# LSTM over four sequences, added to its input as a residual

A Trainium2 kernel in raw Bass, and a series of changes to it. Each change is traced through the code, then its result is given.

The 512 time steps are cut into 64 chunks of 8; a chunk of `x` is 32 rows of (step, sequence), spread with its features over four groups of 32 partitions. The sync engine loads weights and chunks and stores results, the vector engine reorders the weights once, and the tensor engine multiplies the next chunk by `wx` into `x_acc`, from which `make_x_part` adds the bias. For each step the tensor engine adds the products of the hidden state and `wh` to the four `gates` banks, which `inject` has filled with `x_part` through an identity matmul. The vector engine transposes each bank into `turned`, the scalar engine takes tanh (sigmoids are written as tanh of half the argument), and a scan forms the new cell state. Semaphores order every crossing between engines, and most of them count steps or chunks.

## The reference

~~~python
import numpy as np
import jax
import jax.numpy as jnp
def _softmax(x, axis=-1):
    return jax.nn.softmax(x, axis=axis)
def _gelu(x):
    return jax.nn.gelu(x, approximate=True)
def _silu(x):
    return jax.nn.silu(x)
def _sigmoid(x):
    return jax.nn.sigmoid(x)
def _layernorm(x, axis=-1, eps=1e-05):
    m = jnp.mean(x, axis=axis, keepdims=True)
    v = jnp.var(x, axis=axis, keepdims=True)
    return (x - m) / jnp.sqrt(v + eps)
def _scatter_add(tgt, idx, src, axis=0):
    return tgt.at[idx].add(src)
def _segment_sum(src, seg, n):
    return jax.ops.segment_sum(src, seg, n)
kernel_name = 'mk_cond_resid_d1_seqx_r4_6d75ab'
def setup_inputs(seed: int=0):
    np.random.seed(seed)
    _w = jnp.asarray
    def _rec_inputs():
        import jax
        import jax.numpy as jnp
        _rk = jax.random.key(seed)
        x = -0.000125 + 0.9999 * jax.random.normal(jax.random.fold_in(_rk, 1), (4, 512, 256), jnp.float32)
        _lenS = 512 - jax.random.randint(jax.random.fold_in(_rk, 7), (4,), 0, max(1, 512 // 4) + 1, jnp.int32)
        _lenS2 = 512 - jax.random.randint(jax.random.fold_in(_rk, 8), (4,), 0, max(1, 512 // 4) + 1, jnp.int32)
        cond_1024 = -0.00493535 + 1.00056 * jax.random.normal(jax.random.fold_in(_rk, 11), (4, 256), jnp.float32)
        return (x, cond_1024)
    x, cond_1024 = _rec_inputs()
    def _L0_cond_setup():
        import jax, jax.numpy as jnp
        import numpy as np
        D = 256
        H = 256
        N = 64
        T = 128
        def _lstm(x, h0, Wx, Wh, b):
            xW = jnp.einsum('ntd,dk->tnk', x, Wx) + b
            c0 = jnp.zeros_like(h0)
            Hdim = h0.shape[1]
            def step(carry, xw_t):
                prev_h, prev_c = carry
                a = xw_t + prev_h @ Wh
                i = jax.nn.sigmoid(a[:, 0:Hdim])
                f = jax.nn.sigmoid(a[:, Hdim:2 * Hdim])
                o = jax.nn.sigmoid(a[:, 2 * Hdim:3 * Hdim])
                g = jnp.tanh(a[:, 3 * Hdim:4 * Hdim])
                next_c = f * prev_c + i * g
                next_h = o * jnp.tanh(next_c)
                return ((next_h, next_c), next_h)
            _, hs = jax.lax.scan(step, (h0, c0), xW)
            return jnp.transpose(hs, (1, 0, 2))
        key = jax.random.key(seed)
        k1, k2, k3, k4 = jax.random.split(key, 4)
        x = jax.random.normal(k1, (N, T, D), dtype=jnp.float32)
        h0 = jax.random.normal(k2, (N, H), dtype=jnp.float32)
        Wx = jax.random.normal(k3, (D, 4 * H), dtype=jnp.float32) / np.sqrt(D)
        Wh = jax.random.normal(k4, (H, 4 * H), dtype=jnp.float32) / np.sqrt(H)
        b = jnp.zeros((4 * H,), dtype=jnp.float32)
        return {'x': x, 'h0': h0, 'Wx': Wx, 'Wh': Wh, 'b': b}
    _L0_cond_all = _L0_cond_setup()
    _L0_cond_in = {k: v for k, v in _L0_cond_all.items() if k in ('Wx', 'Wh', 'b')}
    del _L0_cond_all
    return {'x': x, 'cond_1024': cond_1024, 'L0_cond_Wx': _L0_cond_in['Wx'], 'L0_cond_Wh': _L0_cond_in['Wh'], 'L0_cond_b': _L0_cond_in['b']}
def reference(x, cond_1024, L0_cond_Wx, L0_cond_Wh, L0_cond_b):
    import jax
    import jax.numpy as jnp
    def _L0_cond_ref(x, h0, Wx, Wh, b):
        import jax, jax.numpy as jnp
        import numpy as np
        D = 256
        H = 256
        N = 64
        T = 128
        def _lstm(x, h0, Wx, Wh, b):
            xW = jnp.einsum('ntd,dk->tnk', x, Wx) + b
            c0 = jnp.zeros_like(h0)
            Hdim = h0.shape[1]
            def step(carry, xw_t):
                prev_h, prev_c = carry
                a = xw_t + prev_h @ Wh
                i = jax.nn.sigmoid(a[:, 0:Hdim])
                f = jax.nn.sigmoid(a[:, Hdim:2 * Hdim])
                o = jax.nn.sigmoid(a[:, 2 * Hdim:3 * Hdim])
                g = jnp.tanh(a[:, 3 * Hdim:4 * Hdim])
                next_c = f * prev_c + i * g
                next_h = o * jnp.tanh(next_c)
                return ((next_h, next_c), next_h)
            _, hs = jax.lax.scan(step, (h0, c0), xW)
            return jnp.transpose(hs, (1, 0, 2))
        return _lstm(x, h0, Wx, Wh, b)
    x = x + _L0_cond_ref(x, cond_1024, L0_cond_Wx, L0_cond_Wh, L0_cond_b)
    return x
_drawn_inputs = setup_inputs
def setup_inputs(seed=0):
    import zlib
    import numpy as np
    out = dict(_drawn_inputs(seed))
    spreads = {'L0_cond_b': (0.0, 0.1)}
    factors = {}
    for name, (base, spread) in spreads.items():
        noise = np.random.default_rng([zlib.crc32(name.encode()), seed]).standard_normal(out[name].shape)
        drawn = base * np.exp(spread * noise) if base else spread * noise
        out[name] = jnp.asarray(drawn.astype(out[name].dtype))
    for name, factor in factors.items():
        out[name] = (out[name] * factor).astype(out[name].dtype)
    return out
~~~

## The kernel

This version passes the check below.

~~~python
import concourse.bass as bass
from concourse import mybir
from contextlib import ExitStack
def lstm_residual_kernel(nc: bass.Bass, x: bass.AP, cond: bass.AP, w_x: bass.AP, w_h: bass.AP, bias: bass.AP,
                         out: bass.AP):
    f32 = mybir.dt.float32
    ACT = mybir.ActivationFunctionType
    ALU = mybir.AluOpType
    N, T, D = x.shape
    Q, M, R = 4, 2, 32
    QD = M * R
    STEPS = R // N
    I, F, O, G = range(4)
    NG = w_h.shape[1] // D
    W = M * R
    BF, BA, BB, BO = range(4)
    BANKS = (BF, BA, BB, BO)
    GC = len(BANKS) * W
    AB = (BA, BB)
    CHUNKS = T // STEPS
    DMA = 16
    K = 3
    WIN = R + N
    PIECES = [(b, slice(c * GC // 2, (c + 1) * GC // 2)) for b in range(M) for c in range(2)]
    FIRST_PIECE_AT = 3
    ctx = ExitStack()
    with ctx:
        def sb(name, shape):
            return ctx.enter_context(nc.sbuf_tensor(name, shape, f32))
        def ps(name, shape):
            return ctx.enter_context(nc.psum_tensor(name, shape, f32))
        def sem(name):
            return ctx.enter_context(nc.semaphore(name))
        wx_raw = sb("wx_raw", [128, M, NG * D])
        wh_raw = sb("wh_raw", [128, M, NG * D])
        wx = sb("wx", [128, M, Q, GC])
        wh = sb("wh", [128, M, Q, GC])
        bias_raw = sb("bias_raw", [128, NG, QD])
        bias_rows = sb("bias_rows", [128, GC])
        ident = sb("ident", [128, 128])
        h0_rows = sb("h0_rows", [128, QD])
        table_probe = sb("table_probe", [128, 2])
        h0_units = sb("h0_units", [128, QD])
        x_next = sb("x_next", [128, QD])
        x_units = sb("x_units", [128, QD])
        x_here = sb("x_here", [128, QD])
        x_part = sb("x_part", [128, GC])
        tanh_f = sb("tanh_f", [128, M, N])
        tanh_o = sb("tanh_o", [128, M, N])
        half_d = sb("half_d", [128, M, N])
        scan_both = sb("scan_both", [128, M, 2 * K * N])
        scan_in = [scan_both[:, m, :] for m in range(M)]
        cell = sb("cell", [128, M, N, K])
        h_pad = sb("h_pad", [128, M, (STEPS + 1) * WIN])
        h_rows = sb("h_rows", [128, QD])
        y_rows = sb("y_rows", [128, QD])
        gates = [ps(f"gates{k}", [128, 512]) for k in BANKS]
        x_acc = ps("x_acc", [128, 512])
        turned_bank = [ps(f"turned_bank{k}", [128, 512]) for k in range(3)]
        turned = [turned_bank[k][:, 0:W] for k in (0, 1, 2)] + [turned_bank[0][:, W:2 * W]]
        tanh_c = [turned_bank[AB[m]][:, W:W + N] for m in range(M)]
        wx_loaded = [sem(f"wx_loaded{b}") for b in range(M)]
        wh_loaded = [sem(f"wh_loaded{b}") for b in range(M)]
        bias_loaded = sem("bias_loaded")
        h0_loaded = sem("h0_loaded")
        zeroed = sem("zeroed")
        ident_zeroed = sem("ident_zeroed")
        ident_made = sem("ident_made")
        wx_made = sem("wx_made")
        wh_made = sem("wh_made")
        bias_made = sem("bias_made")
        h0_turned = sem("h0_turned")
        x_next_loaded = sem("x_next_loaded")
        x_turned = sem("x_turned")
        x_here_loaded = sem("x_here_loaded")
        x_acc_done = sem("x_acc_done")
        x_part_made = sem("x_part_made")
        h_turned_back = sem("h_turned_back")
        y_made = sem("y_made")
        y_stored = sem("y_stored")
        gates_done = [sem(f"gates_done{k}") for k in BANKS]
        gates_turned = [sem(f"gates_turned{k}") for k in BANKS]
        tanh_f_done = sem("tanh_f_done")
        tanh_ig_done = [sem(f"tanh_ig_done{m}") for m in range(M)]
        kept_done = sem("kept_done")
        forgotten = sem("forgotten")
        cell_done = [sem(f"cell_done{m}") for m in range(M)]
        tanh_done = [sem(f"tanh_done{m}") for m in range(M)]
        h_done = [sem(f"h_done{m}") for m in range(M)]
        block = ctx.enter_context(nc.Block())
        def columns_of(k):
            return slice(k * W, (k + 1) * W)
        def h_at(m, t):
            at = (t % STEPS + 1) * WIN
            return h_pad[:, m, at:at + N]
        def h_stationary(m, t):
            start = STEPS * WIN if t == 0 else t * R
            return h_pad[:, m, start:start + R]
        def x_quadrant(ap, t0, q):
            return ap[:, bass.ds(t0, STEPS), q * QD:(q + 1) * QD].rearrange("n t c -> t n c")
        @block.sync
        def _(sp):
            def load_weights(raw, w, loaded):
                for b in range(M):
                    sp.dma_start(raw[:, b, :],
                                 w.rearrange("(q b r) c -> b q r c", q=Q, b=M)[b]).then_inc(loaded[b], DMA)
            load_weights(wx_raw, w_x, wx_loaded)
            for q in range(Q):
                sp.dma_start(x_next[q * R:(q + 1) * R, :], x_quadrant(x, 0, q)).then_inc(x_next_loaded, DMA)
            load_weights(wh_raw, w_h, wh_loaded)
            def load_next(chunk):
                sp.wait_ge(x_turned, chunk)
                for q in range(Q):
                    sp.dma_start(x_next[q * R:(q + 1) * R, :],
                                 x_quadrant(x, chunk * STEPS, q)).then_inc(x_next_loaded, DMA)
            def load_here(chunk):
                for q in range(Q):
                    sp.dma_start(x_here[q * R:(q + 1) * R, :],
                                 x_quadrant(x, chunk * STEPS, q)).then_inc(x_here_loaded, DMA)
            def store(chunk):
                sp.wait_ge(y_made, chunk + 1)
                for q in range(Q):
                    sp.dma_start(x_quadrant(out, chunk * STEPS, q),
                                 y_rows[q * R:(q + 1) * R, :]).then_inc(y_stored, DMA)
                sp.wait_ge(y_stored, (chunk + 1) * (Q * DMA))
            load_next(1)
            load_here(0)
            with sp.Fori(0, CHUNKS - 2) as k:
                load_next(k + 2)
                store(k)
                load_here(k + 1)
            store(CHUNKS - 2)
            load_here(CHUNKS - 1)
            store(CHUNKS - 1)
        @block.gpsimd
        def _(pool):
            nc.gpsimd.memset(ident[:], 0.0).then_inc(ident_zeroed, 1)
            pool.wait_ge(ident_zeroed, 1)
            nc.gpsimd.affine_select(out=ident[:], in_=ident[:], compare_op=ALU.not_equal, fill=1.0, base=0,
                                    pattern=[[-1, 128]], channel_multiplier=1).then_inc(ident_made, 1)
        @block.scalar
        def _(act):
            for q in range(Q):
                act.dma_start(bias_raw[q * R:(q + 1) * R, :, :],
                              bias.rearrange("(g q c) -> q g c", g=NG, q=Q)[q:q + 1, :, :].broadcast_to(
                                  [R, NG, QD])).then_inc(bias_loaded, DMA)
            act.wait_ge(zeroed, 1)
            for q in range(Q):
                act.dma_start(h0_rows[q * R:q * R + N, :], cond[:, q * QD:(q + 1) * QD]).then_inc(h0_loaded, DMA)
            nc.scalar.activation(table_probe[:, 1:2], table_probe[:, 0:1], ACT.Tanh)
            act.wait_ge(zeroed, 2)
            def of_step(k, t):
                return turned[k].rearrange("p (g c) -> p g c", g=M)[:, :, t * N:(t + 1) * N]
            with act.Fori(0, T, STEPS) as t0:
                for t in range(STEPS):
                    now = t0 + (t + 1)
                    act.wait_ge(gates_turned[BF], now)
                    nc.scalar.activation(tanh_f[:], of_step(BF, t), ACT.Tanh).then_inc(tanh_f_done, 1)
                    for m in range(M):
                        act.wait_ge(gates_turned[AB[m]], now)
                        gap = K * N - 1
                        at = K - 1
                        ig = scan_in[m][:, at:at + 2 * gap].rearrange("p (g c) -> p g c", g=2)[:, :, 0:K * (N - 1) + 1:K]
                        nc.scalar.activation(ig, of_step(AB[m], t), ACT.Tanh).then_inc(tanh_ig_done[m], 1)
                    act.wait_ge(gates_turned[BO], now)
                    nc.scalar.activation(tanh_o[:], of_step(BO, t), ACT.Tanh)
                    for m in range(M):
                        act.wait_ge(cell_done[m], now)
                        nc.scalar.activation(tanh_c[m], cell[:, m, :, K - 1], ACT.Tanh, scale=0.5).then_inc(tanh_done[m], 1)
                    nc.scalar.activation(half_d[:], cell[:, :, :, K - 1], ACT.Copy, scale=0.5).then_inc(kept_done, 1)
        @block.vector
        def _(dve):
            def permute(made, raw, factor):
                nc.vector.tensor_scalar(made[:, :, columns_of(BF)], raw[:, F, :, :], 0.5 * factor, None, ALU.mult)
                pairs = made[:, :, BA * W:(BB + 1) * W].rearrange("p q (m g r) -> p q m g r", m=M, g=2)
                for place, (gate, half) in enumerate(((G, 1.0), (I, 0.5))):
                    nc.vector.tensor_scalar(pairs[:, :, :, place, :], raw[:, gate, :, :].rearrange("p q (m r) -> p q m r", m=M),
                                            half * factor, None, ALU.mult)
                return nc.vector.tensor_scalar(made[:, :, columns_of(BO)], raw[:, O, :, :], 0.5 * factor, None, ALU.mult)
            def permute_matrix(made, raw, b, factor, loaded):
                dve.wait_ge(loaded[b], DMA)
                return permute(made[:, b, :, :], raw[:, b, :].rearrange("p (g q c) -> p g q c", g=NG, q=Q), factor)
            def make_x_part(chunk):
                dve.wait_ge(x_acc_done, chunk + 1)
                nc.vector.tensor_tensor(x_part[:], x_acc[:, 0:GC], bias_rows[:], ALU.add).then_inc(x_part_made, 1)
            nc.vector.memset(table_probe[:], 0.0)
            nc.vector.memset(h0_rows[:], 0.0).then_inc(zeroed, 1)
            nc.vector.memset(half_d[:], 0.0)
            for m in range(M):
                nc.vector.memset(scan_in[m][:, 0:K * N:K], 0.0)
                nc.vector.memset(scan_in[m][:, 1:K * N:K], 1.0)
                nc.vector.memset(scan_in[m][:, K * N:2 * K * N:K], 1.0)
            nc.vector.memset(h_pad[:], 0.0).then_inc(zeroed, 1)
            for b in range(M):
                permute_matrix(wx, wx_raw, b, 1.0, wx_loaded).then_inc(wx_made, 1)
            dve.wait_ge(x_next_loaded, Q * DMA)
            nc.vector.transpose(x_units[:], x_next[:]).then_inc(x_turned, 1)
            dve.wait_ge(bias_loaded, Q * DMA)
            permute(bias_rows[:].rearrange("p (q c) -> p q c", q=1),
                    bias_raw[:].rearrange("p g (q c) -> p g q c", q=1), 1.0).then_inc(bias_made, 1)
            permute_matrix(wh, wh_raw, 0, 0.5, wh_loaded).then_inc(wh_made, 1)
            dve.wait_ge(bias_made, 1)
            make_x_part(0)
            permute_matrix(wh, wh_raw, 1, 0.5, wh_loaded).then_inc(wh_made, 1)
            dve.wait_ge(h0_loaded, Q * DMA)
            nc.vector.transpose(h0_units[:], h0_rows[:]).then_inc(h0_turned, 1)
            dve.wait_ge(h0_turned, 1)
            for m in range(M):
                nc.vector.tensor_scalar(h_at(m, -1), h0_units[:, m * R:m * R + N],
                                        2.0, None, ALU.mult).then_inc(h_done[m], 1)
            def turn_back(chunk):
                for m in range(M):
                    dve.wait_ge(h_done[m], chunk * STEPS + (STEPS + 1))
                nc.vector.transpose(h_rows[:], h_pad[:, :, WIN:].rearrange("p m (t c) -> p m t c", c=WIN)[:, :, :, 0:N]
                                    ).then_inc(h_turned_back, 1)
            def residual(chunk):
                dve.wait_ge(h_turned_back, chunk + 1)
                dve.wait_ge(x_here_loaded, (chunk + 1) * (Q * DMA))
                nc.vector.scalar_tensor_tensor(out=y_rows[:], in0=h_rows[:], scalar=0.5, in1=x_here[:],
                                               op0=ALU.mult, op1=ALU.add).then_inc(y_made, 1)
            def step(chunk, t, first, ahead):
                now = chunk * STEPS + (t + 1)
                if not first and t == 0:
                    turn_back(chunk - 1)
                if not first and t == 1:
                    residual(chunk - 1)
                if ahead and t == 2:
                    dve.wait_ge(x_next_loaded, (chunk + 2) * (Q * DMA))
                    nc.vector.transpose(x_units[:], x_next[:]).then_inc(x_turned, 1)
                if ahead and t == STEPS - 1:
                    make_x_part(chunk + 1)
                def turn(k):
                    dve.wait_ge(gates_done[k], now)
                    nc.vector.transpose(turned[k], gates[k][:, 0:W]).then_inc(gates_turned[k], 1)
                def forget():
                    dve.wait_ge(tanh_f_done, now)
                    nc.vector.scalar_tensor_tensor(out=scan_both[:, :, K * N + K - 1:2 * K * N:K], in0=tanh_f[:], scalar=1.0,
                                                   in1=half_d[:], op0=ALU.add, op1=ALU.mult).then_inc(forgotten, 1)
                def update(m):
                    dve.wait_ge(tanh_ig_done[m], now)
                    dve.wait_ge(forgotten, now)
                    nc.vector.tensor_tensor_scan(cell[:, m, :, :].rearrange("p n k -> p (n k)"), scan_in[m][:, 0:K * N],
                                                 scan_in[m][:, K * N:2 * K * N], 0.0, ALU.mult,
                                                 ALU.add).then_inc(cell_done[m], 1)
                def hidden(m):
                    dve.wait_ge(tanh_done[m], now)
                    nc.vector.scalar_tensor_tensor(out=h_at(m, t), in0=tanh_o[:, m, :], scalar=1.0,
                                                   in1=tanh_c[m], op0=ALU.add,
                                                   op1=ALU.mult).then_inc(h_done[m], 1)
                turn(BF)
                turn(BA)
                turn(BB)
                forget()
                turn(BO)
                update(0)
                update(1)
                hidden(0)
                hidden(1)
            for t in range(STEPS):
                step(0, t, True, True)
            with dve.Fori(1, CHUNKS - 1) as k:
                for t in range(STEPS):
                    step(k, t, False, True)
            for t in range(STEPS):
                step(CHUNKS - 1, t, False, False)
            turn_back(CHUNKS - 1)
            residual(CHUNKS - 1)
        @block.tensor
        def _(pe):
            def x_product(b, columns, chunk):
                opens = (b, columns) == PIECES[0]
                if opens:
                    pe.wait_ge(x_turned, chunk + 1)
                for q in range(Q):
                    last = nc.tensor.matmul(x_acc[q * R:(q + 1) * R, columns], x_units[:, b * R:(b + 1) * R],
                                            wx[:, b, q, columns], start=opens, stop=b == M - 1,
                                            tile_position=(0, q * R), skip_group_check=True)
                if (b, columns) == PIECES[-1]:
                    last.then_inc(x_acc_done, 1)
            def inject(k):
                for q in range(Q):
                    nc.tensor.matmul(gates[k][q * R:(q + 1) * R, 0:W], ident[:, q * R:(q + 1) * R],
                                     x_part[:, columns_of(k)], start=True, stop=False,
                                     tile_position=(0, q * R), skip_group_check=True)
            def step(chunk, t, ahead):
                now = chunk * STEPS + (t + 1)
                def recur(b, k):
                    for q in range(Q):
                        last = nc.tensor.matmul(gates[k][q * R:(q + 1) * R, 0:W], h_stationary(b, t),
                                                wh[:, b, q, columns_of(k)], start=False, stop=b == M - 1,
                                                tile_position=(0, q * R), skip_group_check=True)
                    return last
                pe.wait_ge(h_done[0], now)
                recur(0, BF)
                pe.wait_ge(h_done[1], now)
                recur(1, BF).then_inc(gates_done[BF], 1)
                for k in (BA, BB, BO):
                    recur(0, k)
                    recur(1, k).then_inc(gates_done[k], 1)
                if t == STEPS - 1 and ahead:
                    pe.wait_ge(x_part_made, chunk + 2)
                    for k in BANKS:
                        pe.wait_ge(gates_turned[k], now)
                        inject(k)
                if ahead and 0 <= t - FIRST_PIECE_AT < len(PIECES):
                    x_product(*PIECES[t - FIRST_PIECE_AT], chunk + 1)
            pe.wait_ge(wx_made, M)
            for piece in PIECES:
                x_product(*piece, 0)
            pe.wait_ge(ident_made, 1)
            pe.wait_ge(zeroed, 2)
            pe.wait_ge(x_part_made, 1)
            for k in BANKS:
                inject(k)
            pe.wait_ge(wh_made, M)
            with pe.Fori(0, CHUNKS - 1) as k:
                for t in range(STEPS):
                    step(k, t, True)
            for t in range(STEPS):
                step(CHUNKS - 1, t, False)
_INS = ['x', 'cond_1024', 'L0_cond_Wx', 'L0_cond_Wh', 'L0_cond_b']
def kernel(**inputs):
    import numpy as _np
    import concourse.bacc as _bacc
    from concourse import mybir as _mybir
    from concourse.bass_utils import run_bass_kernel_spmd as _run
    nc = _bacc.Bacc("TRN2", target_bir_lowering=False, num_devices=1)
    arrays, args = {}, []
    for name in _INS:
        a = _np.ascontiguousarray(inputs[name])
        arrays[f"in_{name}_dram"] = a
        args.append(nc.dram_tensor(f"in_{name}_dram", a.shape, _mybir.dt.from_np(a.dtype), kind="ExternalInput").ap())
    shape = inputs["x"].shape
    args.append(nc.dram_tensor("out_dram", shape, _mybir.dt.float32, kind="ExternalOutput").ap())
    lstm_residual_kernel(nc, *args)
    r = _run(nc, [arrays], core_ids=[0])
    return r.results[0]["out_dram"]
~~~

## The check

Each version is built for the chip and then run in the instruction-level simulator with its race detector on. The run must end, and the outputs must be finite and agree with the reference within bounds. A version can fail by a data race (a PSUM bank conflict among them), a semaphore race, a deadlock, NaN or inf, wrong values, a read of memory that it has not written, or a refusal by the build. The simulator fills memory that was never written with NaN and refuses most reads of bytes that still belong to an earlier tile.

## Change 1, to the kernel above

~~~diff
--- before.py
+++ after.py
@@ -102,8 +102,9 @@
         def _(sp):
             def load_weights(raw, w, loaded):
                 for b in range(M):
-                    sp.dma_start(raw[:, b, :],
-                                 w.rearrange("(q b r) c -> b q r c", q=Q, b=M)[b]).then_inc(loaded[b], DMA)
+                    for q in range(Q):
+                        at = q * QD + b * R
+                        sp.dma_start(raw[q * R:(q + 1) * R, b, :], w[at:at + R, :]).then_inc(loaded[b], DMA)
             load_weights(wx_raw, w_x, wx_loaded)
             for q in range(Q):
                 sp.dma_start(x_next[q * R:(q + 1) * R, :], x_quadrant(x, 0, q)).then_inc(x_next_loaded, DMA)
@@ -178,7 +179,7 @@
                                             half * factor, None, ALU.mult)
                 return nc.vector.tensor_scalar(made[:, :, columns_of(BO)], raw[:, O, :, :], 0.5 * factor, None, ALU.mult)
             def permute_matrix(made, raw, b, factor, loaded):
-                dve.wait_ge(loaded[b], DMA)
+                dve.wait_ge(loaded[b], Q * DMA)
                 return permute(made[:, b, :, :], raw[:, b, :].rearrange("p (g q c) -> p g q c", g=NG, q=Q), factor)
             def make_x_part(chunk):
                 dve.wait_ge(x_acc_done, chunk + 1)
~~~

The single weight load per block in `load_weights` becomes four loads of `R` rows each, and the wait in `permute_matrix` rises from `DMA` to `Q * DMA`. Two things are to be checked: whether each slice `w[at:at + R, :]` lands on the partitions that the rearranged load filled, and whether `loaded[b]` at `Q * DMA` means that all four transfers of block `b` have landed.

The pattern `"(q b r) c -> b q r c"` takes row `q * 64 + b * 32 + r` of the weight and places it on partition `q * 32 + r` of `raw[:, b, :]`. In the new loop `at = q * QD + b * R` equals `q * 64 + b * 32`, and `w[at:at + R, :]` is 32 rows of 1024 columns sent to partitions `q * R` to `q * R + 31`. For `q` from 0 to 3 the slices cover the 128 partitions once, and every row keeps its partition.

Each of the four transfers adds 16 to `loaded[b]`, which therefore ends at 64, and `Q * DMA` is 64. `wx_loaded` and `wh_loaded` hold one semaphore per block, so a semaphore counts only its own block's four transfers. Since 64 is their whole sum, `dve.wait_ge(loaded[b], Q * DMA)` cannot pass while any transfer still owes an increment.

The four `tensor_scalar` instructions of `permute` follow that wait and read complete data. `wx_made` and `wh_made` each still reach 2, the `M` for which the tensor engine waits.

Verdict: it passes the check.

Result: the version passed the check.

## Change 2, to the kernel above

~~~diff
--- before.py
+++ after.py
@@ -178,7 +178,7 @@
                                             half * factor, None, ALU.mult)
                 return nc.vector.tensor_scalar(made[:, :, columns_of(BO)], raw[:, O, :, :], 0.5 * factor, None, ALU.mult)
             def permute_matrix(made, raw, b, factor, loaded):
-                dve.wait_ge(loaded[b], DMA)
+                dve.wait_ge(loaded[b], Q * DMA)
                 return permute(made[:, b, :, :], raw[:, b, :].rearrange("p (g q c) -> p g q c", g=NG, q=Q), factor)
             def make_x_part(chunk):
                 dve.wait_ge(x_acc_done, chunk + 1)
~~~

The wait on `loaded[b]` in `permute_matrix` rises from `DMA` to `Q * DMA`, and `load_weights` stays as it was. Two things are to be checked: whether the transfers that `load_weights` issues bring each `loaded[b]` to `Q * DMA`, and whether `wx_made` and `wh_made` still reach the `M` for which the tensor engine waits.

For each `b`, `load_weights` issues one `sp.dma_start(raw[:, b, :], ...)` that ends in `.then_inc(loaded[b], DMA)`, which is 16. It is called once for `wx_raw` and once for `wh_raw`, and each call has its own two semaphores. Every `loaded[b]` therefore ends at 16, while `dve.wait_ge(loaded[b], Q * DMA)` asks for 64.

The vector engine meets this wait first in `permute_matrix(wx, wx_raw, 0, 1.0, wx_loaded)` and stops there, 48 short. The first increment of `wx_made` sits on the last instruction of that `permute`, so `wx_made` stays at 0 and `pe.wait_ge(wx_made, M)`, which needs 2, stops the tensor engine. `wh_made` stays at 0 too.

The first `x_turned` increment comes later in the vector block, so the sync engine, with all its weight loads already issued, stops in `load_next(1)` at `sp.wait_ge(x_turned, chunk)`. The scalar engine passes both `zeroed` waits and stops at `gates_turned[BF]` for 1, which `turn(BF)` on the stopped vector engine would supply. All four wait for good.

Verdict: it deadlocks.

Result: the version deadlocked.

~~~text
DeadlockException: Deadlock detected!
simulate(): machine quiescent with 24 timeline(s) still parked — deadlock:
  core 0 I-1567: parked on SemWait { wait: SyncWait { sync_type: semaphore, id: 96, ant_name: Some("barrier_Pool_Activation_PE_DVE_SP_gather"), wait_mode: sem_ge_imm, wait_value: Some(4), wait_reg: None }, receive_overhead_ns: 8 }
  core 0 I-195: parked on SemWait { wait: SyncWait { sync_type: semaphore, id: 125, ant_name: Some("gates_turned0"), wait_mode: sem_ge_reg, wait_value: None, wait_reg: Some("Activation_tmp_192") }, receive_overhead_ns: 8 }
  core 0 I-197: parked on DeviceAcquire { device: Engine { engine: Activation, component: WAIT_STAGE }, role: OTHER, parts: DeviceParts { mask: 65535, mode: 0 } }
[cut]
~~~

## Change 3, on top of change 1

~~~diff
--- before.py
+++ after.py
@@ -52,6 +52,7 @@
         scan_in = [scan_both[:, m, :] for m in range(M)]
         cell = sb("cell", [128, M, N, K])
         h_pad = sb("h_pad", [128, M, (STEPS + 1) * WIN])
+        zeros = sb("zeros", [128, R])
         h_rows = sb("h_rows", [128, QD])
         y_rows = sb("y_rows", [128, QD])
         gates = [ps(f"gates{k}", [128, 512]) for k in BANKS]
@@ -187,6 +188,8 @@
             nc.vector.memset(table_probe[:], 0.0)
             nc.vector.memset(h0_rows[:], 0.0).then_inc(zeroed, 1)
             nc.vector.memset(half_d[:], 0.0)
+            nc.vector.memset(zeros[:], 0.0)
+            nc.vector.memset(x_acc[:], 0.0)
             for m in range(M):
                 nc.vector.memset(scan_in[m][:, 0:K * N:K], 0.0)
                 nc.vector.memset(scan_in[m][:, 1:K * N:K], 1.0)
@@ -283,6 +286,9 @@
                     nc.tensor.matmul(gates[k][q * R:(q + 1) * R, 0:W], ident[:, q * R:(q + 1) * R],
                                      x_part[:, columns_of(k)], start=True, stop=False,
                                      tile_position=(0, q * R), skip_group_check=True)
+            def keep_busy():
+                nc.tensor.matmul(x_acc[0:R, GC:2 * GC], zeros[:], wh[:, 0, 0, :], start=False, stop=True,
+                                 tile_position=(0, 0), skip_group_check=True)
             def step(chunk, t, ahead):
                 now = chunk * STEPS + (t + 1)
                 def recur(b, k):
@@ -298,6 +304,8 @@
                 for k in (BA, BB, BO):
                     recur(0, k)
                     recur(1, k).then_inc(gates_done[k], 1)
+                if t < STEPS - 1 or not ahead:
+                    keep_busy()
                 if t == STEPS - 1 and ahead:
                     pe.wait_ge(x_part_made, chunk + 2)
                     for k in BANKS:
~~~

Buffer `zeros` is added, `zeros` and `x_acc` are cleared, and `keep_busy` multiplies `zeros` into spare columns of `x_acc` in every step but the last of each chunk that has a successor. Two things are to be checked: whether both memsets finish before the tensor engine touches `zeros` or `x_acc`, and whether no `keep_busy` write can overlap the read of `x_acc` in `make_x_part`.

The memsets of `zeros` and `x_acc` stand on the vector queue ahead of the `h_pad` memset, which brings `zeroed` to 2, and ahead of both `wx_made` increments. That queue is strict FIFO according to the Trainium skill (PSUM — Partial Sum Buffer). The first `x_product` write of `x_acc` follows `pe.wait_ge(wx_made, M)`, and the first `keep_busy` also follows `pe.wait_ge(zeroed, 2)` and `pe.wait_ge(wh_made, M)`. Both buffers, and `wh`, are ready by then.

`make_x_part(chunk + 1)` waits for `x_acc_done` at `chunk + 2`, which the last piece raises in step `t` = 6, after that step's `keep_busy`. The same page says that matmuls complete in program order, so this `keep_busy` has ended. Step 7 with `ahead` true has none, and it then waits for `x_part_made` at `chunk + 2`. The next `keep_busy` comes after that wait, hence after the read. The read in `make_x_part(0)` is over once `pe.wait_ge(x_part_made, 1)` has passed, ahead of the first step. In the last chunk every step has one, and `x_part_made` has already reached 64.

The product is zero and lies in columns 256 to 511, outside `x_acc[:, 0:GC]`.

Verdict: it passes the check.

Result: the version passed the check.

## Change 4, on top of change 1

~~~diff
--- before.py
+++ after.py
@@ -179,7 +179,7 @@
                                             half * factor, None, ALU.mult)
                 return nc.vector.tensor_scalar(made[:, :, columns_of(BO)], raw[:, O, :, :], 0.5 * factor, None, ALU.mult)
             def permute_matrix(made, raw, b, factor, loaded):
-                dve.wait_ge(loaded[b], Q * DMA)
+                dve.wait_ge(loaded[b], DMA)
                 return permute(made[:, b, :, :], raw[:, b, :].rearrange("p (g q c) -> p g q c", g=NG, q=Q), factor)
             def make_x_part(chunk):
                 dve.wait_ge(x_acc_done, chunk + 1)
~~~

The wait on `loaded[b]` in `permute_matrix` drops from `Q * DMA` to `DMA`, while `load_weights` keeps issuing four transfers per block. Two things are to be checked: whether `loaded[b]` at `DMA` means that all four quadrants of the block have landed, and whether some other wait orders every write of `wx_raw` and `wh_raw` before `permute` reads it.

In the version it starts from, the loop over `q` issues four transfers per block, each ending in `.then_inc(loaded[b], DMA)`, so `loaded[b]` climbs to 64. The wait now asks for 16. A transfer of 32 rows runs on 16 DMA engines, each of which posts one increment when its own share lands; the Trainium skill (DMA: Bandwidth & Descriptors) says that with several transfers in flight on one semaphore an intermediate value does not tell which bytes have landed. Sixteen counts can come from any of the four quadrants, or be four from each.

The first such wait is in `permute_matrix(wx, wx_raw, 0, 1.0, wx_loaded)`, on `wx_loaded[0]`. Ahead of it the vector block has only memsets, so this wait alone orders the loads of block 0 of `wx_raw` before `permute`, which reads `raw[:, 0, :]` on all 128 partitions. Ahead of the `wh` blocks stand waits on `x_next_loaded`, `bias_loaded` and `x_acc_done`, which count other transfers and products.

The wait at `wx_loaded[0]` can be met by different transfers, and `permute` may read partitions that have not arrived. It is a semaphore race.

Verdict: it fails with a semaphore race.

Result: the version failed with a semaphore race.

~~~text
SemaphoreRace: DVE (I-339) waits for semaphore $100 wx_loaded0 >= 16, which can be met by SP (I-52) (incremented it to 16) and also by SP (I-53) (incremented it to 32): on hardware the wait may pass after either.
~~~

## Change 5, on top of change 3

~~~diff
--- before.py
+++ after.py
@@ -103,9 +103,8 @@
         def _(sp):
             def load_weights(raw, w, loaded):
                 for b in range(M):
-                    for q in range(Q):
-                        at = q * QD + b * R
-                        sp.dma_start(raw[q * R:(q + 1) * R, b, :], w[at:at + R, :]).then_inc(loaded[b], DMA)
+                    sp.dma_start(raw[:, b, :],
+                                 w.rearrange("(q b r) c -> b q r c", q=Q, b=M)[b]).then_inc(loaded[b], DMA)
             load_weights(wx_raw, w_x, wx_loaded)
             for q in range(Q):
                 sp.dma_start(x_next[q * R:(q + 1) * R, :], x_quadrant(x, 0, q)).then_inc(x_next_loaded, DMA)
@@ -311,8 +310,10 @@
                     for k in BANKS:
                         pe.wait_ge(gates_turned[k], now)
                         inject(k)
+                    keep_busy()
                 if ahead and 0 <= t - FIRST_PIECE_AT < len(PIECES):
                     x_product(*PIECES[t - FIRST_PIECE_AT], chunk + 1)
+            pe.wait_ge(zeroed, 2)
             pe.wait_ge(wx_made, M)
             for piece in PIECES:
                 x_product(*piece, 0)
~~~

Each weight block is loaded by one rearranged transfer again, `keep_busy` also runs after the `inject` calls, and the tensor engine waits on `zeroed` before `wx_made`. Two things are to be checked: whether the added `keep_busy` writes `x_acc` only after `make_x_part` has read it, and whether each `loaded[b]` reaches the count for which `permute_matrix` waits.

The added `keep_busy` follows `pe.wait_ge(x_part_made, chunk + 2)` and the four `inject` calls. `make_x_part(chunk + 1)` raises `x_part_made` to that count on the instruction that reads `x_acc`, so the read is over, and the first place holds. The added `pe.wait_ge(zeroed, 2)` is met by the vector engine's opening memsets.

`load_weights` now issues one transfer per block with `.then_inc(loaded[b], DMA)`, so each `loaded[b]` ends at 16. In the version it starts from, `permute_matrix` holds `dve.wait_ge(loaded[b], Q * DMA)`, which asks for 64, and the diff leaves that line alone.

The vector engine stops at `wx_loaded[0]`, 48 short, in its first `permute_matrix`. `wx_made` stays at 0, so the tensor engine passes `zeroed` and stops at `pe.wait_ge(wx_made, M)`. `x_turned` stays at 0, so the sync engine stops in `load_next(1)` with every weight transfer already issued. The scalar engine stops at `gates_turned[BF]`, due from the vector engine. None of the four can move: a deadlock.

Verdict: it deadlocks.

Result: the version deadlocked.

~~~text
DeadlockException: Deadlock detected!
simulate(): machine quiescent with 24 timeline(s) still parked — deadlock:
  core 0 I-1586: parked on SemWait { wait: SyncWait { sync_type: semaphore, id: 96, ant_name: Some("barrier_Pool_Activation_PE_DVE_SP_gather"), wait_mode: sem_ge_imm, wait_value: Some(4), wait_reg: None }, receive_overhead_ns: 8 }
  core 0 I-195: parked on SemWait { wait: SyncWait { sync_type: semaphore, id: 125, ant_name: Some("gates_turned0"), wait_mode: sem_ge_reg, wait_value: None, wait_reg: Some("Activation_tmp_192") }, receive_overhead_ns: 8 }
  core 0 I-197: parked on DeviceAcquire { device: Engine { engine: Activation, component: WAIT_STAGE }, role: OTHER, parts: DeviceParts { mask: 65535, mode: 0 } }
[cut]
~~~

## Change 6, on top of change 1

~~~diff
--- before.py
+++ after.py
@@ -52,6 +52,7 @@
         scan_in = [scan_both[:, m, :] for m in range(M)]
         cell = sb("cell", [128, M, N, K])
         h_pad = sb("h_pad", [128, M, (STEPS + 1) * WIN])
+        zeros = sb("zeros", [128, R])
         h_rows = sb("h_rows", [128, QD])
         y_rows = sb("y_rows", [128, QD])
         gates = [ps(f"gates{k}", [128, 512]) for k in BANKS]
@@ -298,6 +299,8 @@
                 for k in (BA, BB, BO):
                     recur(0, k)
                     recur(1, k).then_inc(gates_done[k], 1)
+                nc.tensor.matmul(x_acc[0:R, GC:2 * GC], zeros[:],
+                                 wh[:, 0, 0, :], start=False, stop=True, tile_position=(0, 0), skip_group_check=True)
                 if t == STEPS - 1 and ahead:
                     pe.wait_ge(x_part_made, chunk + 2)
                     for k in BANKS:
@@ -305,6 +308,7 @@
                         inject(k)
                 if ahead and 0 <= t - FIRST_PIECE_AT < len(PIECES):
                     x_product(*PIECES[t - FIRST_PIECE_AT], chunk + 1)
+            pe.wait_ge(zeroed, 2)
             pe.wait_ge(wx_made, M)
             for piece in PIECES:
                 x_product(*piece, 0)
~~~

Buffer `zeros` is added, every step multiplies it into columns `GC:2 * GC` of `x_acc` after its recurrent products, and the tensor engine waits on `zeroed` earlier. Two things are to be checked: whether `zeros` is written before the matmul reads it, and whether the matmul at `t == STEPS - 1` cannot write `x_acc` while `make_x_part` reads that bank.

The diff declares `zeros = sb("zeros", [128, R])` and reads it as the stationary operand `zeros[:]`. The vector engine's opening memsets write `table_probe`, `h0_rows`, `half_d`, `scan_in` and `h_pad`; the two `zeroed` increments sit on `h0_rows` and `h_pad`. The added `pe.wait_ge(zeroed, 2)` therefore says nothing of `zeros`. In `step(0, 0, True)`, once `h_done` and the recurrent products are through, the new matmul reads `zeros` while all its bytes are unwritten. The check refuses this; on a chip the product would fall in columns 256 to 511, outside `x_acc[:, 0:GC]`.

The second place fails as well. At `t` = 7 the matmul stands ahead of `pe.wait_ge(x_part_made, chunk + 2)`, while `make_x_part(chunk + 1)` may be reading `x_acc` after `x_acc_done` from step 6. Both touch quadrant 0 of one bank, and the Trainium skill (PSUM — Partial Sum Buffer) calls that a collision even for disjoint columns, which on a chip raises an error and can give wrong data.

Step 0 comes seven steps before that, so the unwritten read is met first.

Verdict: it reads memory that it has not written, or goes out of bounds.

Result: the version read memory that it had not written, or went out of bounds.

~~~text
RuntimeError: Attempt to read data for sbuf tensor zeros (id: 26) accessed memory that's uninitialized
~~~
